# A change to a kernel

A Trainium2 kernel in Tile for eight cores. Each change is traced through the code before it is run; then its result is given, and at the end why.

## The inputs

From the reference program:

~~~python
kernel_name = 'mk_metaformer_d1_conv_nchw128_r2_260359'
_drawn_inputs = setup_float32
def setup_float32(seed: int=0):
    np.random.seed(seed)
    _w = jnp.asarray
    def _rec_inputs():
        import jax
        import jax.numpy as jnp
        _gk = jax.random.key(0)
        x = -0.0001636 + 1 * jax.random.normal(jax.random.fold_in(_gk, 1), (16, 64, 112, 112), jnp.float32)
        return x
    x = _rec_inputs()
    def _L0_conv_setup():
        import jax, jax.numpy as jnp
        import numpy as np
        key = jax.random.key(0)
        k1, k2, k3 = jax.random.split(key, 3)
        B, C, H, W = (16, 64, 112, 112)
        x = jax.random.normal(k1, (B, C, H, W), dtype=jnp.float32)
        fan_in = 2 * 3 * 3
        bound = 1.0 / np.sqrt(fan_in)
        conv_w = jax.random.uniform(k2, (1, 2, 3, 3), jnp.float32, -bound, bound)
        conv_b = jax.random.uniform(k3, (1,), jnp.float32, -bound, bound)
        return {'x': x, 'conv_w': conv_w, 'conv_b': conv_b}
    _L0_conv_all = _L0_conv_setup()
    _L0_conv_in = {k: v for k, v in _L0_conv_all.items() if k in ('conv_w', 'conv_b')}
    del _L0_conv_all
    def _L0_ffn_setup():
        import jax, jax.numpy as jnp
        import numpy as np
        B, N, D, C, E, K = (8, 4096, 64, 64, 8, 2)
        key = jax.random.key(0)
        k0, k1, k2 = jax.random.split(key, 3)
        x = jax.random.normal(k0, (B, N, D), dtype=jnp.float32)
        router_w = jax.random.normal(k1, (D, E), dtype=jnp.float32) * 0.05
        router_b = jnp.zeros((E,), dtype=jnp.float32)
        expert_w = jax.random.normal(k2, (E, D, C), dtype=jnp.float32) * (1.0 / np.sqrt(D))
        expert_b = jnp.zeros((E, C), dtype=jnp.float32)
        return {'x': x, 'router_w': router_w, 'router_b': router_b, 'expert_w': expert_w, 'expert_b': expert_b}
    _L0_ffn_all = _L0_ffn_setup()
    _L0_ffn_in = {k: v for k, v in _L0_ffn_all.items() if k in ('router_w', 'router_b', 'expert_w', 'expert_b')}
    del _L0_ffn_all
    return {'x': x, 'L0_conv_conv_w': _L0_conv_in['conv_w'], 'L0_conv_conv_b': _L0_conv_in['conv_b'], 'L0_ffn_router_w': _L0_ffn_in['router_w'], 'L0_ffn_router_b': _L0_ffn_in['router_b'], 'L0_ffn_expert_w': _L0_ffn_in['expert_w'], 'L0_ffn_expert_b': _L0_ffn_in['expert_b']}
def setup_float32(seed=0):
    import zlib
    import numpy as np
    out = dict(_drawn_inputs(seed))
    spreads = {'L0_ffn_router_b': (0.0, 0.1), 'L0_ffn_expert_b': (0.0, 0.1)}
    factors = {}
    for name, (base, spread) in spreads.items():
        noise = np.random.default_rng([zlib.crc32(name.encode()), seed]).standard_normal(out[name].shape)
        drawn = base * np.exp(spread * noise) if base else spread * noise
        out[name] = jnp.asarray(drawn.astype(out[name].dtype))
    for name, factor in factors.items():
        out[name] = (out[name] * factor).astype(out[name].dtype)
    return out
def setup_inputs():
    return {k: jnp.asarray(v).astype(jnp.bfloat16) for k, v in setup_float32(0).items()}
~~~

## The kernel

This version passes the check below.

~~~python
from concourse import bass, mybir
from concourse.libnrt import PhysicalAddress, get_dma_mask_from_physical, logical_to_physical_core_id
from concourse.kernels.custom_comms.operand import DstId, remote_transfer
from concourse.masks import make_identity
BF = mybir.dt.bfloat16
F32 = mybir.dt.float32
ALU = mybir.AluOpType
ACTF = mybir.ActivationFunctionType
AX = mybir.AxisListType
W = 112
H = 112
STAT = [(0, 8), (8, 24), (24, 56), (56, 88), (88, 112)]
ROUTE = [(0, 7), (7, 23), (23, 55), (55, 87), (87, 112)]
BOUNDS = [0, 7] + list(range(15, 104, 8)) + [108, 112]
SEND = [0, 7] + list(range(15, 104, 8)) + [108, 112]
SLOTS = 4
MAXS = 8
LN_EXP_SET = 6
def input_shard_spec():
    return {"x": (("core_a", "core_b", "hbm"), None, None, None)}
def merge(*parts):
    order = []
    for k, (steps, lo, hi) in enumerate(parts):
        for i, f in enumerate(steps):
            order.append((lo + (hi - lo) * (i + 0.5) / len(steps), k, i, f))
    for _, _, _, f in sorted(order, key=lambda t: t[:3]):
        f()
def kernel(tc, ins, outs):
    nc = tc.nc
    x, out = ins["x"], outs[0]
    xv = x.rearrange("b c h w -> (b c) (h w)")
    ov = out.rearrange("(r b) c h w -> r (b c) (h w)", b=2)
    cw, cb = ins["L0_conv_conv_w"], ins["L0_conv_conv_b"]
    wr, br = ins["L0_ffn_router_w"], ins["L0_ffn_router_b"]
    ew, eb = ins["L0_ffn_expert_w"], ins["L0_ffn_expert_b"]
    PS = bass.MemoryType.PSUM
    with tc.sbuf_pool(name="keep", bufs=1) as kp, \
         tc.sbuf_pool(name="yp", bufs=4) as yp, tc.sbuf_pool(name="zp", bufs=6) as zp, \
         tc.sbuf_pool(name="sp", bufs=2) as sp, tc.sbuf_pool(name="rt", bufs=1) as rt, \
         tc.tile_pool(name="pA", bufs=1, space=PS) as pA, tc.tile_pool(name="pM", bufs=2, space=PS) as pM, \
         tc.tile_pool(name="pQ", bufs=3, space=PS) as pQ, tc.tile_pool(name="pacc", bufs=2, space=PS) as pacc:
        xp = kp.tile([128, H * W], BF, name="xp")
        xd = kp.tile([128, 2, H * W], BF, name="xd")
        slots = [kp.tile([128, 7, MAXS * W], BF, name=f"slot{i}") for i in range(SLOTS)]
        rhsA = kp.tile([128, 18], BF, name="rhsA")
        wraw = kp.tile([128, 4, 64], BF, name="wraw")
        cwb = kp.tile([W, 9], BF, name="cwb")
        cbb = kp.tile([W, 1], BF, name="cbb")
        brb = kp.tile([W, 8], BF, name="brb")
        bsel = kp.tile([72, 4, 128], BF, name="bsel")
        one = kp.tile([1, 64], BF, name="one")
        nc.vector.memset(rhsA[:], 0.0)
        nc.vector.memset(rhsA[0:64, 8:9], 1.0 / 64)
        nc.vector.memset(rhsA[64:128, 17:18], 1.0 / 64)
        nc.vector.memset(one[:], 1.0)
        def load_p(a, b):
            nc.sync.dma_start(out=xp[:, a * W:b * W], in_=xv[:, a * W:b * W])
        def load_d(a, b):
            for i in range(2):
                for d in range(2):
                    nc.sync.dma_start(out=xd[64 * d:64 * d + 64, i, a * W:b * W], in_=xv[64 * i:64 * i + 64, a * W:b * W])
        ebx = kp.tile([18, 128], BF, name="ebx")
        nc.vector.memset(ebx[:], 0.0)
        nc.scalar.add_instruction(mybir.InstLoadActFuncSet(name=nc.get_next_instruction_name(), act_func_set_id=LN_EXP_SET, ins=[], outs=[]))
        ident = kp.tile([128, 128], BF, name="ident")
        make_identity(nc, ident[:])
        load_p(0, 8)
        nc.sync.dma_start(out=cwb[:], in_=cw[0, 0].rearrange("a b -> (a b)").unsqueeze(0).broadcast_to([W, 9]))
        nc.sync.dma_start(out=rhsA[0:64, 0:8], in_=wr[:, :])
        nc.sync.dma_start(out=rhsA[64:128, 9:17], in_=wr[:, :])
        load_p(8, 16)
        nc.sync.dma_start(out=cbb[:], in_=cb[:].unsqueeze(0).broadcast_to([W, 1]))
        nc.sync.dma_start(out=brb[:], in_=br[:].unsqueeze(0).broadcast_to([W, 8]))
        load_p(16, 24)
        nc.sync.dma_start(out=wraw[:], in_=ew.rearrange("(p t) d c -> (t d) p c", t=2))
        load_p(24, 48)
        for b in range(2):
            nc.sync.dma_start(out=ebx[9 * b:9 * b + 8, 64 * b:64 * b + 64], in_=eb[:, :])
            nc.sync.dma_start(out=ebx[9 * b + 8:9 * b + 9, 64 * b:64 * b + 64], in_=one[:])
        load_d(0, 16)
        load_p(48, 80)
        load_d(16, 48)
        load_p(80, 112)
        load_d(48, 80)
        load_d(80, 112)
        diag = kp.tile([W, 3, W], BF, name="diag")
        nc.gpsimd.memset(diag[:], 0.0)
        for j in range(3):
            nc.gpsimd.affine_select(out=diag[:, j, :], in_=diag[:, j, :], compare_op=ALU.not_equal, fill=1.0,
                                    base=1 - j, pattern=[[-1, W]], channel_multiplier=1)
        sh = kp.tile([18, 126], BF, name="sh")
        nc.gpsimd.memset(sh[:], 0.0)
        nc.gpsimd.affine_select(out=sh[:], in_=sh[:], compare_op=ALU.not_equal, fill=1.0,
                                base=54, pattern=[[-1, 126]], channel_multiplier=1)
        rhsQ = kp.tile([128, 2], BF, name="rhsQ")
        nc.vector.memset(rhsQ[:], 0.0)
        nc.vector.memset(rhsQ[0:64, 0:1], 1.0 / 64)
        nc.vector.memset(rhsQ[64:128, 1:2], 1.0 / 64)
        eps6 = kp.tile([W, 1], F32, name="eps6")
        eps5 = kp.tile([W, 1], F32, name="eps5")
        one1 = kp.tile([W, 1], F32, name="one1")
        nc.vector.memset(eps6[:], 1e-6)
        nc.vector.memset(eps5[:], 1e-5)
        nc.vector.memset(one1[:], 1.0)
        ones = kp.tile([64, W], BF, name="ones")
        nc.vector.memset(ones[:], 1.0)
        wc = kp.tile([128, 4, 64], BF, name="wc")
        sE = kp.tile([W, 8], F32, name="sE")
        brf = kp.tile([W, 8], F32, name="brf")
        cbf = kp.tile([W, 1], F32, name="cbf")
        band = kp.tile([W, 3, W], BF, name="band")
        XT = kp.tile([W, 224, 64], BF, name="XT")
        GA = kp.tile([W, 224], BF, name="GA")
        LG = kp.tile([W, 224, 9], F32, name="LG")
        SS = kp.tile([W, 224], F32, name="SS")
        MX = kp.tile([W, 224], F32, name="MX")
        VAR = kp.tile([W, 224], F32, name="VAR")
        LN = kp.tile([W, 224], F32, name="LN")
        PM = kp.tile([W, 228], BF, name="PM")
        QA = kp.tile([W, 224, 8], BF, name="QA")
        BW = kp.tile([W, 224, 9], BF, name="BW")
        nc.vector.memset(PM[:, 0:2], 0.0)
        nc.vector.memset(PM[:, 226:228], 0.0)
        def constants1():
            t1 = pM.tile([128, 512], F32, name="misc")
            nc.tensor.matmul(t1[0:W, 0:8], ones[:], rhsA[0:64, 0:8], start=True, stop=True)
            nc.scalar.copy(sE[:], t1[0:W, 0:8])
            order = kp.tile([W, 8], F32, name="order")
            for e in range(8):
                nc.gpsimd.memset(order[:, e:e + 1], -e * 2.0 ** -22)
            nc.gpsimd.tensor_tensor(brf[:], order[:], brb[:], ALU.add)
            nc.vector.tensor_copy(cbf[:], cbb[:])
            tmp = zp.tile([128, 8 * W], BF, name="z")[0:W, 0:3 * W].rearrange("p (a w) -> p a w", a=3)
            taps = cwb[:].rearrange("p (a j) -> p a j", j=3)
            for j in range(3):
                dst = tmp if j else band[:]
                nc.vector.tensor_tensor(dst, diag[:, j, :].unsqueeze(1).broadcast_to([W, 3, W]), taps[:, :, j:j + 1].broadcast_to([W, 3, W]), ALU.mult)
                if j:
                    nc.vector.tensor_tensor(band[:], band[:], tmp, ALU.add)
        def constants2():
            p2 = kp.tile([128, 128], BF, name="p2")
            nc.vector.tensor_copy(p2[:], ident[:])
            for d in range(2):
                blk = p2[64 * d:64 * d + 64, 64 * d:64 * d + 64]
                nc.vector.tensor_scalar(blk, blk, -1.0 / 64, None, ALU.add)
            t0 = pM.tile([128, 512], F32, name="misc")
            nc.tensor.matmul(t0[:, 0:256], p2[:], wraw[:].rearrange("p a c -> p (a c)"), start=True, stop=True)
            nc.vector.tensor_copy(wc[:].rearrange("p a c -> p (a c)"), t0[:, 0:256])
            t2 = pM.tile([128, 512], F32, name="misc")
            for j in range(4):
                nc.tensor.matmul(t2[0:72, 128 * j:128 * j + 128], sh[:, 54 - 18 * j:126 - 18 * j], ebx[:], start=True, stop=True)
            nc.scalar.copy(bsel[:].rearrange("p j c -> p (j c)"), t2[0:72, :])
        def stageA(g):
            steps = []
            for r0 in range(STAT[g][0], STAT[g][1], 8):
                st = {}
                def sq(r0=r0, st=st):
                    st["sq"] = sp.tile([128, 8 * W], BF, name="sq")
                    v = xp[:, r0 * W:(r0 + 8) * W]
                    if g < 2:
                        nc.vector.tensor_tensor(st["sq"][:], v, v, ALU.mult)
                    else:
                        nc.scalar.square(st["sq"][:], v)
                def tr(r0=r0, st=st):
                    early = g < 2
                    if early:
                        xT = pQ.tile([128, 1024], BF, name="qb")[0:W, :]
                    else:
                        xT = pA.tile([W, 8 * 128], BF, name="xT")[:]
                    for i in range(8):
                        nc.tensor.transpose(xT[:, 128 * i:128 * i + 128], xp[:, (r0 + i) * W:(r0 + i + 1) * W], ident[:])
                    nc.scalar.copy(XT[:, 2 * r0:2 * r0 + 16, :].rearrange("p n c -> p (n c)"), xT)
                def tree(r0=r0):
                    lo = max(STAT[g][0], r0 - 8)
                    n0, n = 2 * lo, 2 * (r0 + 8 - lo)
                    u = sp.tile([W, 32, 32], BF, name="u")[:, 0:n, :]
                    nc.vector.tensor_tensor(u, XT[:, n0:n0 + n, 0:32], XT[:, n0:n0 + n, 32:64], ALU.max)
                    nc.vector.tensor_tensor(u[:, :, 0:16], u[:, :, 0:16], u[:, :, 16:32], ALU.max)
                    nc.vector.tensor_tensor(u[:, :, 0:8], u[:, :, 0:8], u[:, :, 8:16], ALU.max)
                    nc.vector.tensor_reduce(MX[:, n0:n0 + n], u[:, :, 0:8], AX.X, ALU.max)
                def lg(r0=r0, st=st):
                    t = pM.tile([128, 512], F32, name="misc")[0:W, 0:160].rearrange("p (r e) -> p r e", e=20)
                    for i in range(8):
                        nc.tensor.matmul(t[:, i, 0:18], xp[:, (r0 + i) * W:(r0 + i + 1) * W], rhsA[:], start=True, stop=True)
                    for i in range(8):
                        nc.tensor.matmul(t[:, i, 18:20], st["sq"][:, i * W:(i + 1) * W], rhsQ[:], start=True, stop=True)
                    nc.scalar.copy(LG[:, 2 * r0:2 * r0 + 16, :].rearrange("p (r b) e -> p r (b e)", b=2), t[:, :, 0:18])
                    nc.scalar.copy(SS[:, 2 * r0:2 * r0 + 16].rearrange("p (r b) -> p r b", b=2), t[:, :, 18:20])
                steps += [sq, tr, lg]
                if (r0 - STAT[g][0]) % 16 == 8 or r0 + 8 == STAT[g][1]:
                    steps.append(tree)
            return steps
        def route(g):
            s0, s1 = 2 * STAT[g][0], 2 * STAT[g][1]
            n0, n1 = 2 * ROUTE[g][0], 2 * ROUTE[g][1]
            n = n1 - n0
            NM = 66
            st = {}
            m = LG[:, n0:n1, 8]
            def new(name):
                return rt.tile([W, NM], F32, name=name)[:, 0:n]
            def b8(ap):
                return ap.unsqueeze(2).broadcast_to([W, n, 8])
            k = s1 - s0
            ms, vs = LG[:, s0:s1, 8], VAR[:, s0:s1]
            def var():
                t = rt.tile([W, 64], F32, name="t0")[:, 0:k]
                nc.vector.tensor_tensor(t, ms, ms, ALU.mult)
                nc.vector.tensor_tensor(vs, SS[:, s0:s1], t, ALU.subtract)
                nc.vector.tensor_scalar(vs, vs, 0.0, None, ALU.max)
                nc.scalar.activation(LN[:, s0:s1], vs, ACTF.Ln, bias=eps6[:])
                st["r"] = rt.tile([W, 64], F32, name="t1")[:, 0:k]
                nc.scalar.activation(st["r"], LN[:, s0:s1], ACTF.Exp, scale=-0.5)
            def lgc():
                lc = st["lc"] = rt.tile([W, NM, 8], F32, name="lc")[:, 0:n, :]
                nc.gpsimd.tensor_tensor(lc, m.unsqueeze(2).broadcast_to([W, n, 8]), sE[:].unsqueeze(1).broadcast_to([W, n, 8]), ALU.mult)
                nc.gpsimd.tensor_tensor(lc, LG[:, n0:n1, 0:8], lc, ALU.subtract)
            def pooled():
                u = rt.tile([W, 64], F32, name="t2")[:, 0:k]
                nc.vector.tensor_tensor(u, MX[:, s0:s1], ms, ALU.subtract)
                nc.vector.tensor_tensor(PM[:, s0 + 2:s1 + 2], u, st["r"], ALU.mult)
            def conv():
                c = st["c"] = pM.tile([128, 512], F32, name="misc")
                for a in range(3):
                    nc.tensor.matmul(c[0:W, 0:n], band[:, a, :], PM[:, n0 + 2 * a:n1 + 2 * a], start=a == 0, stop=a == 2)
                y = st["y"] = new("y")
                nc.vector.tensor_scalar(y, c[0:W, 0:n], cbf[:, 0:1], -80.0, ALU.add, ALU.max)
                nc.scalar.activation(y, y, ACTF.Exp, scale=-1.0)
                nc.scalar.activation(y, y, ACTF.Ln, bias=one1[:])
            def sig():
                y = st["y"]
                nc.vector.scalar_tensor_tensor(y, LN[:, n0:n1], 0.5, y, ALU.mult, ALU.add)
                nc.scalar.activation(y, y, ACTF.Exp, scale=-1.0)
            def gate():
                y = st["y"]
                a, t = new("a"), new("t3")
                st["g"] = a
                st["t"] = t
                nc.vector.tensor_scalar(a, y, 1.0, None, ALU.add)
                nc.vector.tensor_tensor(t, a, a, ALU.mult)
                nc.vector.tensor_tensor(t, t, VAR[:, n0:n1], ALU.mult)
                nc.scalar.activation(t, t, ACTF.Ln, bias=eps5[:])
                nc.scalar.activation(t, t, ACTF.Exp, scale=-0.5)
                nc.vector.tensor_scalar(GA[:, n0:n1], y, 1.0, None, ALU.add)
                nc.vector.scalar_tensor_tensor(BW[:, n0:n1, 8], m, -1.0, y, ALU.mult, ALU.mult)
                for q in range(n0, n1, 32):
                    e = min(q + 32, n1)
                    nc.gpsimd.tensor_tensor(XT[:, q:e, :], XT[:, q:e, :], GA[:, q:e].unsqueeze(2).broadcast_to([W, e - q, 64]), ALU.mult)
            def logits():
                lc = st["lc"]
                nc.vector.tensor_tensor(st["g"], st["g"], st["t"], ALU.mult)
                nc.vector.tensor_tensor(lc, lc, b8(st["g"]), ALU.mult)
                nc.vector.tensor_tensor(lc, lc, brf[:].unsqueeze(1).broadcast_to([W, n, 8]), ALU.add)
            def top1():
                lc = st["lc"]
                m1 = new("m1")
                nc.vector.tensor_reduce(m1, lc, AX.X, ALU.max)
                nc.vector.tensor_tensor(lc, lc, b8(m1), ALU.subtract)
                ed = st["ed"] = rt.tile([W, NM, 8], F32, name="ed")[:, 0:n, :]
                nc.scalar.activation(ed, lc, ACTF.Exp)
            def top2():
                lc, ed = st["lc"], st["ed"]
                nc.vector.scalar_tensor_tensor(lc, lc, 0.0, ed, ALU.is_ge, ALU.subtract)
                e2, p1 = new("e2"), new("p1")
                st["e2"], st["p1"] = e2, p1
                nc.vector.tensor_reduce(e2, lc, AX.X, ALU.min)
                nc.vector.tensor_scalar(e2, e2, -1.0, None, ALU.mult)
                nc.scalar.activation(p1, e2, ACTF.Ln, bias=one1[:])
                nc.scalar.activation(p1, p1, ACTF.Exp, scale=-1.0)
            def pick():
                lc, ed = st["lc"], st["ed"]
                nc.vector.tensor_tensor(lc, ed, b8(st["e2"]), ALU.is_ge)
                nc.vector.tensor_tensor(lc, lc, ed, ALU.mult)
            def weigh():
                lc, p1 = st["lc"], st["p1"]
                pg = new("m1")
                nc.vector.tensor_tensor(pg, p1, st["g"], ALU.mult)
                nc.vector.tensor_tensor(QA[:, n0:n1, 0:8], lc, b8(pg), ALU.mult)
                nc.vector.tensor_tensor(BW[:, n0:n1, 0:8], lc, b8(p1), ALU.mult)
            return [var, lgc, pooled, conv, sig, gate, logits, top1, top2, pick, weigh]
        ytile = {}
        chunks = {}
        class Chunk:
            def __init__(self, k):
                self.r0, self.r1 = BOUNDS[k], BOUNDS[k + 1]
                self.nr = self.r1 - self.r0
                self.nh = (self.nr + 3) // 4
                self.hb = [self.r0 + (self.nr * i + self.nh - 1) // self.nh for i in range(self.nh + 1)]
                self.sg = max(i for i in range(len(SEND)) if SEND[i] <= self.r0)
                self.z = {}
            def spread(self, p):
                for b in range(2):
                    qb = pQ.tile([128, 1024], BF, name="qb")
                    for i in range(self.nr):
                        for d in range(2):
                            nc.tensor.transpose(qb[64 * d:64 * d + 64, i * W:(i + 1) * W],
                                                QA[:, 2 * (self.r0 + i) + b, 2 * p + d:2 * p + d + 1].broadcast_to([W, 64]),
                                                ident[0:W, 0:W])
                    n = self.nr * W
                    z = zp.tile([128, 8 * W], BF, name="z")
                    nc.vector.tensor_tensor(z[:, 0:n], xd[:, b, self.r0 * W:self.r1 * W], qb[:, 0:n], ALU.mult)
                    self.z[p, b] = z
            def bias(self):
                bp = pM.tile([128, 1024], BF, name="misc")
                self.bs = sp.tile([72, 2 * W], BF, name="bws")
                for h in range(self.nh):
                    q = 18 * (self.hb[h + 1] - self.hb[h])
                    nc.tensor.transpose(bp[0:q, h * W:(h + 1) * W],
                                        BW[:, 2 * self.hb[h]:2 * self.hb[h + 1], :].rearrange("p n e -> p (n e)"), ident[0:W, 0:W])
                    nc.scalar.copy(self.bs[0:q, h * W:(h + 1) * W], bp[0:q, h * W:(h + 1) * W])
            def resid(self):
                self.acc = [pacc.tile([128, 4 * W], F32, name="acc") for _ in range(self.nh)]
                for h in range(self.nh):
                    a, k = self.acc[h], self.hb[h + 1] - self.hb[h]
                    for j in range(k):
                        r = self.hb[h] + j
                        nc.tensor.matmul(a[:, j * W:(j + 1) * W], XT[:, 2 * r:2 * r + 2, :].rearrange("p n c -> p (n c)"), ident[0:W, 0:W],
                                         start=j == 0, stop=False, skip_group_check=True)
                    for j in range(k):
                        nc.tensor.matmul(a[:, j * W:(j + 1) * W], bsel[0:18 * k, j, :], self.bs[0:18 * k, h * W:(h + 1) * W],
                                         start=False, stop=False, skip_group_check=True)
            def main(self, p):
                for h in range(self.nh):
                    a, n = self.acc[h], (self.hb[h + 1] - self.hb[h]) * W
                    o = (self.hb[h] - self.r0) * W
                    for b in range(2):
                        nc.tensor.matmul(a[64 * b:64 * b + 64, 0:n], wc[:, p, :], self.z[p, b][:, o:o + n],
                                         start=False, stop=p == 3, skip_group_check=True)
                    if p == 3:
                        if self.sg not in ytile:
                            ytile[self.sg] = yp.tile([128, MAXS * W], BF, name="yt")
                        c = (self.hb[h] - SEND[self.sg]) * W
                        nc.scalar.copy(ytile[self.sg][:, c:c + n], a[:, 0:n])
                if p == 3 and self.r1 in SEND:
                    send(self.sg)
        NB = len(BOUNDS) - 1
        def stageB(g):
            steps = []
            for k in range(NB):
                if not (ROUTE[g][0] <= BOUNDS[k] < ROUTE[g][1]):
                    continue
                c = chunks[k] = Chunk(k)
                steps.append(lambda c=c: c.spread(0))
                if k == 0:
                    steps.append(c.bias)
                else:
                    steps.append(lambda k=k: chunks[k - 1].main(3))
                if k and BOUNDS[k] == ROUTE[g][0]:
                    steps.append(c.bias)
                steps.append(lambda c=c: c.spread(1))
                def mid(k=k, c=c, g=g):
                    c.resid()
                    if k + 1 < NB and BOUNDS[k + 1] < ROUTE[g][1]:
                        chunks[k + 1].bias()
                steps.append(mid)
                steps.append(lambda c=c: c.main(0))
                for p in (2, 3):
                    steps.append(lambda c=c, p=p: c.spread(p))
                    steps.append(lambda c=c, p=p: c.main(p - 1))
                if k == NB - 1:
                    steps.append(lambda c=c: c.main(3))
            return steps
        def send(sg):
            cols = slice(SEND[sg] * W, SEND[sg + 1] * W)
            T = (SEND[sg + 1] - SEND[sg]) * W
            yt = ytile[sg]
            slot = slots[sg % SLOTS][:, :, 0:T]
            with tc.collective(replica_groups=[list(range(8))], shared_outs=[slot], sems=1, alternate_barrier_sems=True) as cc:
                (recv,) = cc.sems
                for arm in tc.SwitchCoreId([mybir.EngineType.Pool]):
                    rank = arm.logical % 8
                    if rank == 0:
                        cc.wait_entry_barrier(synchronizes=[slot])
                        cc.wait_inc(recv, 7 * 8, acquire=[slot])
                    else:
                        dst = logical_to_physical_core_id(arm.logical % 128 - rank, arm.node_id_4, trn_type="TRN2")
                        mask = get_dma_mask_from_physical(arm.pa.phys, dst)
                        eng = [e for e in range(16) if mask >> e & 1][:8]
                        pa = PhysicalAddress.from_phys(dst)
                        cc.remote_dma_fused([remote_transfer(
                            dst_ids=[DstId(rid=pa.rid, pnc=pa.pnc)], dma_engine_mask=sum(1 << e for e in eng),
                            remote_sem=recv.sem, src=yt[:, 0:T], dst=slot[:, rank - 1, :])])
            for arm in tc.SwitchCoreId([mybir.EngineType.SP]):
                if arm.logical % 8 == 0:
                    nc.sync.dma_start(out=ov[0][:, cols], in_=yt[:, 0:T])
                    nc.sync.dma_start(out=ov[1:8, :, cols].rearrange("r p t -> p r t"), in_=slot)
        E = mybir.EngineType
        with tc.manual_schedule(engines={E.PE, E.Activation, E.DVE, E.Pool}):
            sq0, tr0, lg0, tree0 = stageA(0)
            a1, a2 = stageA(1), stageA(2)
            var, lgc, pooled, conv, sig, gate, logits, top1, top2, pick, weigh = route(0)
            sq0()
            tr0()
            lg0()
            constants1()
            tree0()
            var()
            lgc()
            a1[0]()
            pooled()
            a1[1]()
            conv()
            a1[2]()
            sig()
            gate()
            a1[3]()
            logits()
            top1()
            a1[4]()
            top2()
            a1[5]()
            pick()
            weigh()
            constants2()
            a1[6]()
            merge((route(1), 0, 1.2), (stageB(0), 0, 1), (a2[0:7], 0, 1))
            merge((a2[7:], 0, 0.3), (stageB(1), 0, 1), (route(2), 0.35, 0.95))
            merge((stageA(3), 0, 0.45), (stageB(2), 0, 1), (route(3), 0.5, 0.9))
            merge((stageA(4), 0, 0.45), (stageB(3), 0, 1), (route(4), 0.5, 0.9))
            merge((stageB(4), 0, 1))
~~~

## The check

Each version is built for the chip and then run in the instruction-level simulator with its race detector on. The run must end, and the outputs must be finite and agree with the reference within bounds. A version can fail by a data race, a semaphore race, a deadlock, NaN or inf, wrong values, a read of memory that it has not written, or a refusal by the build. The simulator fills memory that was never written with NaN and refuses most reads of bytes that still belong to an earlier tile. Tile gives a tile its slot at its first write; tiles of one tag take their slots in the order in which the code first writes them, while other ready work may be reordered; a deadlock over slots is found when the kernel is built.

## Change 1, to the kernel above

~~~diff
--- before.py
+++ after.py
@@ -9,8 +9,8 @@
 AX = mybir.AxisListType
 W = 112
 H = 112
-STAT = [(0, 8), (8, 24), (24, 56), (56, 88), (88, 112)]
-ROUTE = [(0, 7), (7, 23), (23, 55), (55, 87), (87, 112)]
+STAT = [(0, 16), (16, 48), (48, 80), (80, 112)]
+ROUTE = [(0, 15), (15, 47), (47, 79), (79, 112)]
 BOUNDS = [0, 7] + list(range(15, 104, 8)) + [108, 112]
 SEND = [0, 7] + list(range(15, 104, 8)) + [108, 112]
 SLOTS = 4
@@ -71,15 +71,16 @@
         load_p(8, 16)
         nc.sync.dma_start(out=cbb[:], in_=cb[:].unsqueeze(0).broadcast_to([W, 1]))
         nc.sync.dma_start(out=brb[:], in_=br[:].unsqueeze(0).broadcast_to([W, 8]))
-        load_p(16, 24)
+        load_p(16, 32)
         nc.sync.dma_start(out=wraw[:], in_=ew.rearrange("(p t) d c -> (t d) p c", t=2))
-        load_p(24, 48)
         for b in range(2):
             nc.sync.dma_start(out=ebx[9 * b:9 * b + 8, 64 * b:64 * b + 64], in_=eb[:, :])
             nc.sync.dma_start(out=ebx[9 * b + 8:9 * b + 9, 64 * b:64 * b + 64], in_=one[:])
+        load_p(32, 48)
         load_d(0, 16)
+        load_d(16, 32)
         load_p(48, 80)
-        load_d(16, 48)
+        load_d(32, 48)
         load_p(80, 112)
         load_d(48, 80)
         load_d(80, 112)
@@ -386,12 +387,17 @@
                     nc.sync.dma_start(out=ov[1:8, :, cols].rearrange("r p t -> p r t"), in_=slot)
         E = mybir.EngineType
         with tc.manual_schedule(engines={E.PE, E.Activation, E.DVE, E.Pool}):
-            sq0, tr0, lg0, tree0 = stageA(0)
-            a1, a2 = stageA(1), stageA(2)
+            sq0, tr0, lg0, sq1, tr1, lg1, tree0 = stageA(0)
+            a1 = stageA(1)
+            a2 = stageA(2)
+            a3 = stageA(3)
             var, lgc, pooled, conv, sig, gate, logits, top1, top2, pick, weigh = route(0)
             sq0()
             tr0()
+            sq1()
             lg0()
+            tr1()
+            lg1()
             constants1()
             tree0()
             var()
@@ -405,16 +411,17 @@
             gate()
             a1[3]()
             logits()
+            a1[4]()
             top1()
-            a1[4]()
+            a1[5]()
             top2()
-            a1[5]()
+            a1[7]()
             pick()
+            a1[8]()
             weigh()
+            a1[9]()
             constants2()
-            a1[6]()
-            merge((route(1), 0, 1.2), (stageB(0), 0, 1), (a2[0:7], 0, 1))
-            merge((a2[7:], 0, 0.3), (stageB(1), 0, 1), (route(2), 0.35, 0.95))
-            merge((stageA(3), 0, 0.45), (stageB(2), 0, 1), (route(3), 0.5, 0.9))
-            merge((stageA(4), 0, 0.45), (stageB(3), 0, 1), (route(4), 0.5, 0.9))
-            merge((stageB(4), 0, 1))
+        merge((a1[6:7] + a1[10:], 0, 0.1), (route(1), 0, 0.8), (stageB(0), 0, 1), (a2[:7], 0.6, 1))
+        merge((a2[7:], 0, 0.2), (stageB(1), 0, 1), (route(2), 0.2, 0.7), (a3, 0.6, 1))
+        merge((stageB(2), 0, 1), (route(3), 0.1, 0.6))
+        merge((stageB(3), 0, 1))
~~~

### Trace

1. Hunks in order.
 - `STAT`/`ROUTE` go from five groups to four. This touches the row ranges of LG, SS, MX, VAR, LN, PM, XT, GA, QA and BW.
 - The loads are re-split: `load_p(16, 32)`, `load_p(32, 48)`, `load_d(16, 32)`, `load_d(32, 48)`. This touches xp and xd.
 - The prologue unpacks seven steps of `stageA(0)` and interleaves two row blocks (tags `sq`, `qb`, `misc`). `a3` is new.
 - The middle of the prologue calls `a1[4]`, `a1[5]`, `a1[7]`, `a1[8]`, `a1[9]` at new places. `a1[6]` leaves it.
 - There are four merges in place of five, with other intervals. They are indented by 8 spaces, outside `with tc.manual_schedule`.

2. Shapes. The largest group is `ROUTE[3]` = (79, 112), so n = 66, which equals `NM = 66`. For `STAT`, k = 64 at most, and `rt.tile([W, 64])` holds it. `tree` covers at most 16 rows, so u takes 32 of its 32 middle entries. `conv` for group 0 reads PM up to column 30 + 4 = 34, that is rows 0 to 15, and `STAT[0]` ends at 16. Group 1 reads up to 98, row 47; group 2 up to 162, row 79; group 3 up to 228, the zeroed tail. All fit.

3. Loads. The xp pieces are 0-8, 8-16, 16-32, 32-48, 48-80, 80-112. The xd pieces are 0-16, 16-32, 32-48, 48-80, 80-112. Both cover all 112 rows once, and no 8-row block straddles two pieces.

4. Does the unpack fit? `stageA(0)` has r0 = 0 giving sq, tr, lg (0 % 16 is not 8, and 8 is not 16), then r0 = 8 giving sq, tr, lg, tree. Seven steps, seven names. The order `sq0, tr0, sq1, lg0, tr1, lg1` keeps two `sq` tiles alive, and `sp` has `bufs=2`. `tree0` follows both transposes.

5. Indices of `a1 = stageA(1)`, rows 16 to 48:
 - 0-2: sq, tr, lg of row 16.
 - 3-5: the same for row 24; 6: tree of rows 16-32.
 - 7-9: sq, tr, lg of row 32.
 - 10-12: sq, tr, lg of row 40; 13: tree of rows 32-48.
 The prologue calls 0, 1, 2, 3, 4, 5, 7, 8, 9. Left over are 6 and 10 to 13, exactly `a1[6:7] + a1[10:]`. Nothing is lost, but rows 40 to 47 now have their statistics produced inside the first merge.

6. Does that merge place them ahead of `route(1)`? The position is `lo + (hi - lo) * (i + 0.5) / len(steps)`.
 - Five leftover steps over 0 to 0.1: tree at 0.01, sq40 at 0.03, tr40 at 0.05, lg40 at 0.07, tree at 0.09.
 - Eleven route steps over 0 to 0.8: var at 0.8 * 0.5 / 11 = 0.0364, lgc at 0.109, pooled at 0.182.
 - `stageB(0)` has 18 steps, so its first is at 0.028.
 The sorted order is therefore tree, spread, sq40, var, tr40, lg40, and so on. `var` of group 1 is issued before `lg40`.

7. What does that `var` read? For g = 1, s0 = 32 and s1 = 96. `ms = LG[:, s0:s1, 8]` and `SS[:, s0:s1]` take entries 32 to 95. The writer of entries 80 to 95 is `lg` with r0 = 40: `nc.scalar.copy(LG[:, 2 * r0:2 * r0 + 16, :]...` and the matching copy into SS. No other line writes them, LG and SS have no memset, and both come from `kp` with one allocation. Earlier lg calls covered r0 = 0, 8, 16, 24, 32, entries 0 to 79.

8. Could the scheduler rescue this, now that the merge is outside manual scheduling? Tile derives dependencies from the order in which code accesses a tile. With the read traced first, the later copy is a write after a read and must stay behind it. Reordering cannot put `lg40` ahead, so the first instruction, `nc.vector.tensor_tensor(t, ms, ms, ALU.mult)`, reads sixteen unwritten columns on every schedule. The next one, `vs = SS - t`, does the same with SS.

9. Consequence. The simulator holds NaN in those bytes, so t and the subtraction carry NaN. Even if `tensor_scalar(vs, vs, 0.0, None, ALU.max)` were to return 0 for NaN, r for rows 40 to 47 would be exp(-0.5 ln 1e-6) = 1000 rather than the true factor, and PM, LN and the gate would be wrong. `var` is never called again for group 1.

10. Same question for the other merges. In the second, `a2[7:]` is seven steps over 0 to 0.2, the last at 0.186; `route(2)` var is at 0.2 + 0.5 * 0.5 / 11 = 0.223. Correct order. `a3` ends within the second merge, before `route(3)` in the third. `pooled` of group 1 at 0.182 follows the last tree at 0.09, and `lgc` at 0.109 follows lg40. Only `var` is early.

11. Chunk boundaries: 15, 47 and 79 all stand in `BOUNDS`, so `BOUNDS[k] == ROUTE[g][0]` calls `bias` for each group's first chunk, and the previous `main(3)` runs in the new group before `resid` takes the two `acc` slots.

12. Could the build deadlock first without the manual order? The earliest unissued instruction in code order has all its predecessors done. Its tag's slots are handed out in code order, and the code order itself frees them: six `z` tiles cover three spreads, and two `acc` tiles are freed by `main(3)`. No slot cycle appears. How the builder treats the collective outside that block is not printed.

13. Weighing. The certain fault is group 1's `var` reading LG and SS entries 80 to 95 before `lg40` has written them, at the start of the first merge and before any dependent result. No build fault was found ahead of it. The forecast is a read of never-written memory; if reported by its effect, it would show as NaN.

Verdict before the run: it reads memory that it has not written, or goes out of bounds (chance of passing: 4 in 100).

### Result

The version read memory that it had not written, or went out of bounds.

~~~text
concourse.bass_interp.WorkerFailure: Worker process crashed during simulation: 1 (exit code 1), 2 (exit code 1), 3 (exit code 1), 4 (exit code 1), 5 (exit code 1), 6 (exit code 1), 7 (exit code 1), 8 (exit code 1)
Worker 1 raised RuntimeError: Attempt to read data for sbuf tensor LG_217 (id: 35) accessed memory that's partially uninitialized
(The other workers' errors are in this exception's `raised`, and on stderr.)
~~~

## Trying a fix

Step 6 already found this. The message's `LG_217` is the tile named `LG`, whose `ms = LG[:, s0:s1, 8]` takes entries 32 to 95 for group 1. Entries 80 to 95 are missing because `var` at 0.0364 precedes `lg40` at 0.07, which makes the range only partially initialised.

~~~diff
--- before.py
+++ after.py
@@ -422,5 +422,5 @@
             a1[9]()
             constants2()
-        merge((a1[6:7] + a1[10:], 0, 0.1), (route(1), 0, 0.8), (stageB(0), 0, 1), (a2[:7], 0.6, 1))
+        merge((a1[6:7] + a1[10:], 0, 0.1), (route(1), 0.1, 0.8), (stageB(0), 0, 1), (a2[:7], 0.6, 1))
         merge((a2[7:], 0, 0.2), (stageB(1), 0, 1), (route(2), 0.2, 0.7), (a3, 0.6, 1))
         merge((stageB(2), 0, 1), (route(3), 0.1, 0.6))
~~~

With `route(1)` over 0.1 to 0.8, `var` stands at about 0.132, behind `lg40` at 0.07 and the last tree at 0.09. `weigh` stands at about 0.768, before the merge ends. The other merges already place statistics first, and slot demand is unchanged. What remains is a race or wrong sums that the early stop hid, since the merges run outside manual scheduling; the code shows no such fault, so a pass is likely. Chance of passing: 80 in 100.

The patched version passed the check.

The pass confirms that the order was the fault, and the new interval cures it: `var` now sorts at 0.132, behind `lg40` at 0.07. The four groups and the interleaving stay. `route(1)` gives up its part from 0 to 0.1 of the merge. Calling the leftover `stageA(1)` steps ahead of that merge would also mend the order. The patched version was not run on a chip.

## Why change 1 failed

The deciding rule comes from the code: `merge` sorts by position, with ties broken by list and step number, and knows no producer, so the intervals and step counts have to put the statistics ahead of the `var` that reads them. In the passing kernel the seven `stageA(1)` steps all ran before the first merge, so every entry that `var` of group 1 reads was written before it.

By the code, a chip would also compute wrong values: `VAR`, `LN` and the pooled factors of rows 40 to 47 would come from whatever those bytes held. Not run.

The trace in hindsight. The forecast before the first run was right; steps 6 and 7 decided it. One clause is too broad, without bearing on the fault: step 3 says that no 8-row block straddles two load pieces. This holds for the `xp` blocks of `stageA`, but not for `xd`, where the chunk of rows 15 to 22 spans the pieces 0-16 and 16-32.

The result settles the doubt of steps 9 and 13 about how the fault would show: the simulator refused the read itself, so the NaN path and the factor of 1000 were not reached. It also shows that the build got through, which step 12 could only argue. The patched version keeps the merges outside the manual block and passes, so the collective there did no harm in the check.

The trace named no second fault, and the run of the patched version showed none.

To carry over. When regrouping moves producer steps into a list merged by fractional position with their consumer, compute the position of the last producer and of the first consumer from the actual step counts. Check this for every entry range that the consumer reads.
